# A change to a kernel

A Trainium2 kernel in raw Bass. Each change is traced through the code before it is run; then its result is given, and at the end why.

## The inputs

From the reference program:

~~~python
kernel_name = 'mk_prb_d2_jaxref_r8_4517a7'
~~~

The reference program's inputs, by name, type and shape:

~~~text
L0_attn_h: float32 [16, 256, 128]
L0_attn_Wqvk: float32 [128, 384]
L0_attn_Wo: float32 [128, 128]
L0_ffn_router_w: float32 [8, 128]
L0_ffn_router_b: float32 [8]
L0_ffn_W: float32 [8, 128, 256]
L0_ffn_V: float32 [8, 128, 256]
L0_ffn_W_out: float32 [8, 256, 128]
L1_attn_Wq: float32 [8, 16, 16]
L1_attn_Wk: float32 [8, 16, 16]
L1_attn_Wv: float32 [8, 16, 16]
L1_attn_W1: float32 [128, 128]
L1_attn_W2: float32 [128, 128]
L1_attn_gn_w: float32 [128]
L1_attn_gn_b: float32 [128]
L1_ffn_Wr: float32 [128, 8]
L1_ffn_br: float32 [8]
L1_ffn_W1: float32 [8, 128, 512]
L1_ffn_b1: float32 [8, 512]
L1_ffn_W2: float32 [8, 512, 128]
L1_ffn_b2: float32 [8, 128]
~~~

## The kernel

This version passes the check below. Parts that the changes do not touch are left out, as marked.

~~~python
from contextlib import ExitStack
import concourse.bass as bass
from concourse import mybir
F32 = mybir.dt.float32
F32R = mybir.dt.float32r
BF16 = mybir.dt.bfloat16
U32 = mybir.dt.uint32
ALU = mybir.AluOpType
ACT = mybir.ActivationFunctionType
AX = mybir.AxisListType
ds = bass.ds
P = 128
B, S, D = 16, 256, 128
N = B * S
NT = N // P
TB = S // P
EPS = 1e-5
H0, HD0 = 16, 8
H1, HD1 = 8, 16
E = 8
# ... lines 21 to 26 left out
CLEARS = 8
# ... lines 28 to 44 left out
PROJ1 = 2 * P + E
UNITS = E * FC
AHEAD = 3
def build(nc, a, out):
    ctx = ExitStack()
    with ctx:
        def sb(name, shape, dt=F32, where=ctx):
            return where.enter_context(nc.sbuf_tensor(name, shape, dt))
        def sem(name):
            return ctx.enter_context(nc.semaphore(name))
# ... lines 55 to 62 left out
        y_tok = dram("y_tok", [2 * N, D])
# ... lines 64 to 66 left out
        before = sb("before", [P, P], BF16)
        ones_h = sb("ones_h", [P, P], BF16)
        moments = sb("moments", [P, NT, 2])
        var = sb("var", [P, NT])
        std = sb("std", [P, NT])
        rstd = sb("rstd", [P, NT])
        shift = sb("shift", [P, NT])
        w1_raw = sb("w1_raw", [P, 2 * P + PROJ1])
        w1_qk = [sb(f"w1_qk_{i}", [P, 2 * P]) for i in ("hi", "lo")]
# ... lines 76 to 82 stand in the diff
        eps = sb("eps", [P, 1])
        warm = sb("warm", [P, 1])
        rb1_s = sb("rb1_s", [P, H1])
        gates = sb("gates", [P, NT, E])
        pick_p = sb("pick_p", [P, 2, NT])
        era = ExitStack()
        y_top = sb("y_top", [P, NT, D], where=era)
        v_all = sb("v_all", [P, NT, H0 + 1, HD0], where=era)
        logits0 = sb("logits0", [P, NT, E], where=era)
        w_q = sb("w_q", [P, P], where=era)
        w_k = sb("w_k", [P, P], where=era)
        w_vr = sb("w_vr", [P, D + E], where=era)
        rb0 = sb("rb0", [P, E], where=era)
        w_o = sb("w_o", [P, D], where=era)
# ... lines 97 to 141 left out
        era = ExitStack()
        x_hl = sb("x_hl", [P, 2, N], where=era)
        gT = sb("gT", [P, 2 * P], where=era)
        w1_h = sb("w1_h", [P, E, FH1], where=era)
        w1_l = sb("w1_l", [P, E, FH1], where=era)
        w_raw = sb("w_raw", [P, 2, FH1], where=era)
        w1_first = sb("w1_first", [P, FH1], where=era)
# ... lines 149 to 155 stand in the diff
            p1 = sb("p1", [P, NT, E], where=part)
            p1_s = sb("p1_s", [P, 3, NT], where=part)
            p1_x = sb("p1_x", [P, 2, NT, E], where=part)
# ... lines 159 to 165 stand in the diff
            with ExitStack() as sub:
                sc = sb("sc", [P, 2, 3, 512], where=sub)
                v1_ring = sb("v1_ring", [P, 2, TB, H1, HD1], where=sub)
                o1_ring = sb("o1_ring", [P, 2, S], where=sub)
                ret = sb("ret", [P, 4, TB, D], where=sub)
                sq = sb("sq", [P, 2, TB, D], where=sub)
                ss1, sd1, rs1 = (sb(n, [P, 2, TB, H1], where=sub) for n in ("ss1", "sd1", "rs1"))
                z = sb("z", [P, 2, TB, D], where=sub)
                zT = sb("zT", [P, 2, S], where=sub)
                at1_ring = sb("at1_ring", [P, 2, TB, D], where=sub)
        with ExitStack() as part:
            acc = sb("acc", [P, BLK], where=part)
# ... lines 178 to 184 left out
        ps = ctx.enter_context(nc.psum_tensor("ps", [P, 8, 512], F32))
        x_in = [sem(f"x_in{c}") for c in range(len(ARRIVE) - 1)]
        w_in, late_in, experts_in = sem("w_in"), sem("late_in"), sem("experts_in")
# ... lines 188 to 194 left out
        xn_ready = sem("xn_ready")
        xn_second = sem("xn_second")
        kept = [sem(f"kept{v}") for v in range(4)]
        tr_done = sem("tr_done")
# ... lines 199 to 220 left out
        x1_half = sem("x1_half")
        xh_put, xl_put = sem("xh_put"), sem("xl_put")
        p1_mm = sem("p1_mm")
# ... lines 224 to 230 stand in the diff
        ss_done, sd_done, z_a, z_b, z_done, zt_mm, zt_put = (
            sem(n) for n in ("ss_done", "sd_done", "z_a", "z_b", "z_done", "zt_mm", "zt_put"))
        gates_done, gt_mm, gt_put, gates_out = (
# ... lines 234 to 240 left out
        CREDIT = 2
        credits = [qk_res, qk_lo, v_mm, v_put, xl_put, qk1_scaled, qk1_res, qk1_lo, p1_mm, lg1_put]
        block = ctx.enter_context(nc.Block())
        def num(g): return g[0] * RING + g[1]
# ... lines 245 to 247 left out
        def known(g): return isinstance(g[0], int)
# ... lines 249 to 261 left out
        def half_ring(g, after):
            return (g[1] - after) // 2 % 2
# ... lines 264 to 271 left out
        def wait_kept(eng, times):
            for v in range(4):
                eng.wait_ge(kept[v], times * 16 * B // 4)
# ... lines 275 to 280 left out
        def r32(ap):
            return ap.bitcast(F32R)
        def run_sequences(eng, step, peel=0):
            for b in range(peel):
                step(b, b % 4)
            with eng.Fori(peel // 4, B // 4 - 1) as ii:
                for v in range(4):
                    step(ii * 4 + v, v)
            for b in range(B - 4, B):
                step(b, b % 4)
        def filled(b, v, each):
            return b // 4 * each if isinstance(b, int) else (b - v) * (each // 4)
        def more(b, k):
            return not isinstance(b, int) or b + k < B
        def ps_t1(u): return ps[:, u, 0:S]
        def ps_qk1(u): return ps[:, 2 + u, :]
        def ps_p1(u, t): return ps[:, 4 + 2 * u + t, 0:PROJ1]
        def p1_both(u): return ps[:, 4 + 2 * u:6 + 2 * u, 0:PROJ1]
# ... lines 299 to 302 left out
        ps_zt = ps[:, 7, S:2 * S]
# ... lines 304 to 323 left out
        def _(sp):
# ... lines 325 to 327 left out
            for dst, name in ((tables[:, :, :], "tables"), (rank_e[:, :, :], "rank_e"), (places[:, :], "places"), (w_o[:, :], "w_o"),
                              (w1_raw[:, :], "w1_raw"), (upto[:, :], "upto"), (w2_a[:, :], "w2_a"), (gn_w[:, :], "gn_w"),
                              (gn_b[:, :], "gn_b"), (rb1[:, :], "rb1"), (b2[:, :], "b2")):
                sp.dma_start(dst, a[name]).then_inc(late_in, 16)
            def keep_parts(b, v):
                sp.wait_ge(qk_lo, b + 1 + CREDIT)
                sp.dma_start(qk_parts[ds(b, 1)].rearrange("o c i p t -> p (o c i) t"), qk_p[:, v, :, :, :].rearrange("p c i t -> p (c i) t"))\
                  .then_inc(qk_stored[v], 16)
            def load_pair(b, half, r):
                rows = 3 * HD0
# ... lines 338 to 341 left out
                for j in range(3):
                    sp.dma_start(q_st[j * rows:(j + 1) * rows, r, :, :].rearrange("p h t -> p (h t)"), src).then_inc(stack_in[r], 16)
            def keep_xn(b, v):
                sp.wait_ge(xn_ready, (b + 1) * TB)
                sp.dma_start(x_rows[ds(b * S, S)].rearrange("(t p) d -> p t d", p=P), xn_ring[:, v, :, :]).then_inc(kept[v], 16)
# ... lines 347 to 380 left out
            def clear(c):
                rows = y_tok.rearrange("(p r) d -> p (r d)", p=P).rearrange("p (c n k) -> p c n k", c=CLEARS, k=512)
                sp.dma_start(rows[:, c], zero[:, :].unsqueeze(1).broadcast_to([P, 2 * N * D // P // CLEARS // 512, 512])).then_inc(cleared, 16)
# ... lines 384 to 408 left out
            sp.dma_start(gam[:, :, :], a["gam"]).then_inc(late_in, 16)
# ... lines 410 to 413 left out
            for u in range(2):
                load_raw("w1_e", u, u)
            def keep_parts1(b, v):
                sp.wait_ge(qk1_lo, b + 1 + CREDIT)
                sp.dma_start(qk_parts[ds(b, 1)].rearrange("o c i p t -> p (o c i) t"), qk1_p[:, v, :, :, :].rearrange("p c i t -> p (c i) t"))\
                  .then_inc(qk1_stored[v], 16)
            def keep_x(b, v):
                sp.wait_ge(xl_put, b + 1 + CREDIT)
                sp.dma_start(x_hl[:, :, ds(b * S, S)], xr[:, v, :, :]).then_inc(kept[v], 16)
            for b in range(2):
                keep_x(b, b)
            qk1_rows = qk_parts.rearrange("b c i (d h) t -> b c (i d) (h t)", d=HD1)
            def load_sequence(b, r, loaded):
                load_queries(b, r, loaded)
                load_keys(b, r, loaded)
            def load_queries(b, r, loaded):
                rows = 3 * HD1
                src = qk1_rows[ds(b, 1), 0].rearrange("o (i d) c -> (o d) i c", d=HD1)
                for j, parts in enumerate((3, 3, 2)):
                    sp.dma_start(q1_st[j * rows:j * rows + parts * HD1, ds(r, 1), :, :].rearrange("p o h t -> p (o h t)"),
                                 src[:, 0:parts, :]).then_inc(loaded, 16)
            def load_keys(b, r, loaded):
                rows = 3 * HD1
                for first, end, parts in ((0, 2, 3), (2, 3, 2)):
                    src = qk1_rows[ds(b, 1), 1, first * HD1:end * HD1].rearrange("o d c -> (o d) c")
                    n = (end - first) * HD1
                    sp.dma_start(k1_st[first * rows:first * rows + n * parts, ds(r, 1), :, :].rearrange("p o h t -> p (o h t)"),
                                 src.unsqueeze(1).broadcast_to([n, parts, H1 * S])).then_inc(loaded, 16)
            def keep1(b, v):
                if more(b, 2):
                    keep_x(b + 2, (v + 2) % 4)
                keep_parts1(b, v)
            for b in range(4):
                if b == 2:
                    for n in range(2):
                        sp.wait_ge(qk1_stored[n], 32)
                        load_sequence(n, n, stack1_in[n])
                keep1(b, b)
            load_first(0)
            with sp.Fori(1, B // 4 - 1) as ii:
                for v in range(4):
                    keep1(ii * 4 + v, v)
            for b in range(B - 4, B):
                keep1(b, b % 4)
                for n, after in ((2, B - 4), (3, B - 1)):
                    if b == after:
                        sp.wait_ge(qk1_stored[n], 32)
                        load_sequence(n, n, stack1_in[n])
            for v in range(4):
                sp.wait_ge(qk1_stored[v], 16 * (B // 4 + 1))
# ... lines 464 to 487 left out
            def load_gate(j, e):
                sp.dma_start(gate_b[:, e, :], gate_rows[e:e + 1, ds(j * BLK, BLK)].broadcast_to([P, BLK])).then_inc(gate_in[e], 16)
# ... lines 490 to 512 left out
        def _(pool):
            for s in credits:
                pool.sem_inc(s, CREDIT)
# ... lines 516 to 524 left out
            def low0(b, v):
                pool.wait_ge(qk_mid, b + 1)
                nc.gpsimd.tensor_tensor(qk_p[:, v, :, 2, :], qk_rest[:, v % 2, :, :], qk_p[:, v, :, 1, :], ALU.subtract).then_inc(qk_lo, 1)
            def middle_parts(b, v):
                pool.wait_ge(qk_res, b + 1 + CREDIT)
# ... lines 530 to 539 left out
            pool.wait_ge(v_put, B + CREDIT)
            for u in range(2):
                put_values(u, u)
            def mark_tiles():
                pool.wait_ge(tiles_marked, 1)
                nc.gpsimd.tensor_tensor(of_tile[:, :, 0, :], in_tile[:, :, :],
                                        places[:, P + 2 * NT:].unsqueeze(2).broadcast_to([P, 2 * NT, ST]), ALU.mult).then_inc(tiles_known, 1)
                nc.gpsimd.tensor_tensor(of_tile[:, :, 1, :], in_tile[:, :, :],
                                        places[:, P:P + 2 * NT].unsqueeze(2).broadcast_to([P, 2 * NT, ST]), ALU.mult).then_inc(tiles_known, 1)
            def collect(first, end):
                for c in range(first, end):
                    pool.indirect_dma_start(out=xg[:, c, :], out_offset=None, in_=x_rows,
                                            in_offset=bass.IndirectOffsetOnAxis(ap=tok_in[:, c:c + 1], axis=0)).then_inc(expert_rows, 16)
# ... lines 553 to 557 left out
            for b in range(B - 2):
# ... lines 559 to 565 left out
                if b in (2, 3):
                    collect((b - 2) * ST // 2, (b - 1) * ST // 2)
                if b == MIDDLE * RING // GPB0 - 1:
# ... lines 569 to 586 stand in the diff
                pool.wait_ge(first_in, e * 16 + 16)
                nc.gpsimd.tensor_tensor(w_raw[:, v, :], w_raw[:, v, :], w1_first[:, :], ALU.subtract).then_inc(centred, 1)
            for b in range(3, 5):
                values(b, b % 2)
            centre(0, 0)
            def step(b, u, e):
                if not isinstance(b, int) or b == 3:
                    pool.wait_ge(pv1_done, b * 2 + 2)
                    values(b + 2, u % 2)
                if more(b, -1) and (not isinstance(b, int) or b >= 1):
                    pool.wait_ge(z_a, b)
                    tiles = z[:, 1 - u % 2, :, :]
                    nc.gpsimd.tensor_tensor(tiles, tiles, gn_w[:, :].unsqueeze(1).broadcast_to([P, TB, D]), ALU.mult).then_inc(z_b, 1)
                    pool.wait_ge(z_b, b)
                    nc.gpsimd.tensor_tensor(tiles, tiles, sg[:, ds((b - 1) * TB, TB), :], ALU.add).then_inc(z_done, 1)
                if u % 2 == 1 and more(b, 1):
                    centre(e + 1, 1 - u // 2)
                if u % 2 == 0 and more(b, 0):
                    pool.wait_ge(w1_hi, e + 1)
                    nc.gpsimd.tensor_tensor(r32(w1_l[:, ds(e, 1), :].rearrange("p o f -> p (o f)")), w_raw[:, u // 2, :],
                                            w1_h[:, ds(e, 1), :].rearrange("p o f -> p (o f)"), ALU.subtract).then_inc(w1_lo, 1)
            def put_ones():
                nc.gpsimd.memset(x_hl[0:1, 0, :], 1.0).then_inc(ones_put, 1)
                nc.gpsimd.memset(x_hl[0:1, 1, :], 0.0).then_inc(ones_put, 1)
            def low_w2(e):
                pool.wait_ge(w2_hi, e + 1)
                nc.gpsimd.tensor_tensor(r32(w2_l[:, e, :]), w_raw[:, e % 2, :], w2_h[:, e, :], ALU.subtract).then_inc(w2_lo, 1)
# ... lines 614 to 617 left out
            with pool.Fori(1, 3) as ii:
                for u in range(4):
                    step(ii * 4 + u, u, ii * 2 + u // 2)
                    tiles = ds((ii * 4 + (u - 4)) * (NT // PARTS), NT // PARTS)
                    nc.gpsimd.tensor_tensor(order[:, tiles, :, :], order[:, tiles, :, :],
                                            p1[:, tiles, :].unsqueeze(2).broadcast_to([P, NT // PARTS, E, E]), ALU.mult).then_inc(gates_done, 1)
# ... lines 624 to 627 left out
            def add_expert(j, e):
                pool.wait_ge(yv, j * E + e + 1)
                if e:
                    if e > 1:
                        pool.wait_ge(summed, j * (E - 1) + e - 1)
                    nc.gpsimd.tensor_tensor(acc[:, :], acc[:, :], yt[:, e % 2, :], ALU.add).then_inc(summed, 1)
# ... lines 634 to 643 left out
        def _(act):
            for dst, name in ((ident[:, :], "ident"), (w_q[:, :], "w_q"), (w_k[:, :], "w_k"), (w_vr[:, :], "w_vr"), (rb0[:, :], "rb0")):
                act.dma_start(dst, a[name]).then_inc(w_in, 16)
            def deviation(b, v):
                act.wait_ge(moments_done, (b + 1) * TB)
                nc.scalar.activation(std[:, v * TB:(v + 1) * TB], mom0[:, v, :, 1], ACT.Sqrt, bias=eps[:, 0:1]).then_inc(std_ready, 1)
            def normalise0(b, v):
                act.wait_ge(rstd_ready, 2 * b + 2)
                for t in range(TB):
                    n = v * TB + t
                    nc.scalar.activation(xn_ring[:, v, t, :], x[:, ds(b * TB + t, 1), :].rearrange("p o c -> p (o c)"), ACT.Identity,
                                         bias=shift[:, n:n + 1], scale=rstd[:, n:n + 1]).then_inc(xn_ready, 1)
            def parts0(b, v):
# ... lines 657 to 660 left out
                act.wait_ge(qk_stored[v], filled(b, v, 16) + 16)
                nc.scalar.activation(qk_p[:, v, :, 0, :], ps_qk(u).rearrange("p (c t) -> p c t", c=2), ACT.Copy).then_inc(qk_hi, 1)
                act.wait_ge(v_mm, b + 1 + CREDIT)
                nc.scalar.activation(v_all[:, ds(b * TB, TB), :, :].rearrange("p t h d -> p t (h d)"),
                                     ps_v(u), ACT.Copy).then_inc(v_put, 1)
                if more(b, 3):
                    if not isinstance(b, int) or b >= 1:
                        act.wait_ge(tr_done, b)
                        act.wait_ge(kept[(v + 3) % 4], filled(b + 3, (v + 3) % 4, 16))
# ... lines 670 to 678 left out
            def negate_max(g):
# ... lines 680 to 682 left out
                nc.scalar.activation(m_neg[:, at(g, 4), :], ps_m, ACT.Copy, scale=-1.0).then_inc(mneg_done, 1)
            def evacuate(g):
# ... lines 685 to 687 left out
                nc.scalar.activation(o_ring[:, at(g, 2), :], ps_o, ACT.Copy).then_inc(o_evac, 1)
            def put_heads0(b, u):
# ... lines 690 to 692 left out
                nc.scalar.activation(wvn[:, u, :], ps_wv, ACT.Copy).then_inc(wvn_done, 1)
            wait_kept(act, 1)
            act.wait_ge(qk_lo, B + CREDIT)
# ... lines 696 to 713 left out
            def middle():
                for c in range(SLOTS // 512):
                    act.wait_ge(xgt_mm, c + 1)
                    nc.scalar.activation(xgT[:, c * 512:(c + 1) * 512], ps[:, c, :], ACT.Copy).then_inc(xgt_put, 1)
# ... lines 718 to 726 left out
            def put_down(e):
                act.wait_ge(down_mm, e + 1)
                nc.scalar.activation(y_sb[:, 2 * e:2 * e + 2, :].rearrange("p c d -> p (c d)"), ps[:, 4 + e % 2, 0:2 * D], ACT.Copy)\
                  .then_inc(y_put, 1)
            run_slots(act, G0, slot, middle, peel=2, tail=TAIL0)
            def deviation1(n, tiles):
# ... lines 733 to 747 stand in the diff
                act.wait_ge(kept[v], filled(b, v, 16) + 16 * B // 4)
                nc.scalar.activation(r32(xr[:, v, 0, :]), ps_t1(v % 2), ACT.Copy).then_inc(xh_put, 1)
# ... lines 750 to 768 stand in the diff
            normalise(1, 1)
            high_x(0, 0)
            normalise(2, 0)
            high_x(1, 1)
            def step1(b, v):
                parts(b, v)
                if isinstance(b, int) and b == 3:
# ... lines 776 to 782 stand in the diff
                if known_block(j) != 0 or m >= 4:
                    act.wait_ge(y_mm, n - 3)
                nc.scalar.activation(r32(f_h[:, m % 4, :]), ps[:, m % 4, :], ACT.Relu).then_inc(f_hi, 1)
            def put_heads(g):
                heads = ps_r1.rearrange("p (t h r) -> p t h r", t=TB, h=GH)[:, :, :, 0:HD1]
# ... lines 788 to 799 left out
                nc.scalar.activation(sq[:, u, :, g[1] % 2 * GH * HD1:(g[1] % 2 + 1) * GH * HD1]
                                     .rearrange("p t (h d) -> p t h d", h=GH), heads, ACT.Square).then_inc(ret_put, 1)
            def evacuate1(g):
                act.wait_ge(pv1_done, num(g) + 1)
                if past(g, 2):
# ... lines 805 to 810 stand in the diff
                    for v in range(3):
                        act.wait_ge(kept[v], 2 * 16 * B // 4)
                    act.wait_ge(qk1_lo, B + CREDIT)
                b = due(g, 5)
                if b is not None:
                    act.wait_ge(ss_done, b + 1)
                    if past(g, 9):
                        act.wait_ge(rden_done, b - 1)
                    nc.scalar.activation(sd1[:, half_ring(g, 5), :, :], ss1[:, half_ring(g, 5), :, :], ACT.Sqrt,
                                         bias=eps[:, 0:1], scale=1.0 / HD1).then_inc(sd_done, 1)
                if within(g, G1):
# ... lines 822 to 824 left out
                    nc.scalar.activation(sc[:, u, 2, :], ps_sc(u, 2), ACT.Copy).then_inc(copied, 1)
# ... lines 826 to 831 left out
                if b is not None:
# ... lines 833 to 835 left out
                    nc.scalar.activation(at1_ring[:, half_ring(g, 8), :, :].rearrange("p t c -> p (t c)"), ps_at1, ACT.Copy).then_inc(at_put, 1)
                if known(g) and num(g) == GATES:
                    act.wait_ge(gt_mm, 1)
                    nc.scalar.activation(gT[:, :], ps_at1, ACT.Copy).then_inc(gt_put, 1)
                if past(g, 2) and within(plus(g, -2), G1):
                    put_heads(plus(g, -2))
                b = due(g, 7)
                if b is not None:
# ... lines 844 to 850 stand in the diff
                    nc.scalar.activation(r32(w1_h[:, ds(e, 1), :].rearrange("p o f -> p (o f)")), w_raw[:, v, :], ACT.Copy).then_inc(w1_hi, 1)
                if known(g) and 0 <= num(g) - G1 - 2 < AHEAD:
                    hidden_unit(0, num(g) - G1 - 2)
# ... lines 854 to 859 left out
        def _(dve):
# ... lines 861 to 866 left out
            def scale_of(b, v):
                some = slice(v * TB, (v + 1) * TB)
                dve.wait_ge(std_ready, b + 1)
                if not isinstance(b, int) or b >= 4:
                    dve.wait_ge(xn_ready, b * TB - 3 * TB)
                nc.vector.reciprocal(rstd[:, some], std[:, some]).then_inc(rstd_ready, 1)
                dve.wait_ge(rstd_ready, 2 * b + 1)
                nc.vector.scalar_tensor_tensor(out=shift[:, some], in0=mom0[:, v, :, 0], scalar=-1.0, in1=rstd[:, some],
                                               op0=ALU.mult, op1=ALU.mult).then_inc(rstd_ready, 1)
            def turn_x(b, u):
                dve.wait_ge(tr_done, b + 1)
# ... lines 878 to 884 left out
            def parts0(b, v):
# ... lines 886 to 899 left out
                if isinstance(b, int) and b == B - 4:
                    dve.wait_ge(late_in, 11 * 16)
# ... lines 902 to 916 left out
            step = [0]
            def then(instruction):
                step[0] += 1
                instruction.then_inc(routed, 1)
                dve.wait_ge(routed, step[0])
            by_expert = [P, NT, E]
            dve.wait_ge(v_put, B + CREDIT)
# ... lines 924 to 933 left out
            def pick_first(c):
# ... lines 935 to 938 left out
                if c:
                    nc.vector.tensor_tensor(chosen[:, :, :], picked[:, 0, :, :], picked[:, 1, :, :], ALU.add).then_inc(counted, 1)
                    nc.vector.tensor_tensor(r_s[:, 0, 0, :], r_s[:, 3, 0, :], r_s[:, 2, 0, :], ALU.subtract).then_inc(pick_d, 1)
# ... lines 942 to 1062 left out
            def divide(g):
# ... lines 1064 to 1070 left out
                nc.vector.tensor_tensor(wv_tok[:, u, :, k * GH * HD0:(k + 1) * GH * HD0].rearrange("p t (h d) -> p t h d", h=GH),
                                        heads[:, :, :, 0:HD0], rden[:, at(g, 2), :, :].unsqueeze(3).broadcast_to([P, TB, GH, HD0]), ALU.mult).then_inc(wv_put, 1)
            def add_attention(b):
# ... lines 1074 to 1077 left out
                nc.vector.tensor_tensor(tiles, tiles, ps_wv.rearrange("p (t c) -> p t c", t=TB), ALU.add).then_inc(x_attn, 1)
            def add_expert(k, u, c):
# ... lines 1080 to 1085 left out
                for v in range(NT // 8):
                    tile = ds(k * (NT // 8) + v, 1)
                    row = x[:, tile, :].rearrange("p o c -> p (o c)")
                    nc.vector.scalar_tensor_tensor(out=row, in0=(y_top, y_more)[c][:, tile, :].rearrange("p o c -> p (o c)"),
                                                   scalar=pick_p[:, c, tile], in1=row, op0=ALU.mult, op1=ALU.add).then_inc(x1_half, 1)
# ... lines 1091 to 1096 left out
            def middle():
                for e in range(E):
# ... lines 1099 to 1101 left out
                    nc.vector.tensor_tensor(act_t[:, :, :].rearrange("p c t -> p (c t)"), ps[:, 2 + e % 2, :],
                                            act_s[:, :, :].rearrange("p c t -> p (c t)"), ALU.mult).then_inc(gate_s, 1)
# ... lines 1104 to 1106 left out
                    nc.vector.tensor_tensor(act_g[:, e % 2, :, :].rearrange("p c t -> p (c t)"), ps[:, e % 2, :],
                                            act_t[:, :, :].rearrange("p c t -> p (c t)"), ALU.mult).then_inc(gated, 1)
# ... lines 1109 to 1112 left out
                    if e == 4:
                        split_layer1(w1_p, w1_raw[:, 2 * P:])
            run_slots(dve, G0, slot, middle, peel=2, tail=TAIL0)
            def shift_of(n, tiles):
                dve.wait_ge(std_ready, B + n)
                nc.vector.reciprocal(rstd[:, tiles], std[:, tiles]).then_inc(rstd_ready, 1)
                dve.wait_ge(rstd_ready, 2 * B + 2 * n - 1)
# ... lines 1120 to 1158 stand in the diff
                parts(b, v)
                if isinstance(b, int) and b == 3:
                    shift_of(2, LATE)
            run_sequences(dve, step1, peel=4)
            rest1(B - 1, 3)
            dve.wait_ge(qk1_res, B + CREDIT)
            def slot(g, late=False):
                u = at(g, 2)
                if known(g) and num(g) == 1:
                    for v in range(2):
                        dve.wait_ge(kept[v], 2 * 16 * B // 4)
                if within(g, G1):
                    dve.wait_ge(s1_done, num(g) + 1)
                    if past(g, 2):
                        dve.wait_ge(pv1_done, num(g) - 1)
                    nc.vector.tensor_tensor(sc[:, u, 0:2, :].rearrange("p c (h t) -> p (c h) t", h=GH),
                                            ps[:, 3 * u:3 * u + 2, :].rearrange("p c (h t) -> p (c h) t", h=GH),
                                            upto[:, :].unsqueeze(1).broadcast_to([P, 2 * GH, P]), ALU.mult).then_inc(masked, 1)
                b, v = due(g, 4), half_ring(g, 4)
# ... lines 1178 to 1184 left out
                if b is not None:
# ... lines 1186 to 1191 left out
                    nc.vector.tensor_tensor(z[:, v, :, :].rearrange("p t (h d) -> p t h d", h=H1),
                                            ret[:, (g[1] - 5) // 2 % 4, :, :].rearrange("p t (h d) -> p t h d", h=H1),
                                            rs1[:, v, :, :].unsqueeze(3).broadcast_to([P, TB, H1, HD1]), ALU.mult).then_inc(z_a, 1)
                b, v = due(g, 8), half_ring(g, 8)
                if b is not None:
                    dve.wait_ge(at_put, b + 1)
                    tiles = x[:, ds(b * TB, TB), :]
                    nc.vector.tensor_tensor(tiles, tiles, at1_ring[:, v, :, :], ALU.add).then_inc(x_attn, 1)
# ... lines 1200 to 1214 left out
                    split_unit(0, 0)
                if known(g) and num(g) == G1 + 5:
                    split_unit(0, 1)
# ... lines 1218 to 1223 stand in the diff
            def normalise_probs():
                dve.wait_ge(pick_e, 2)
                then(nc.vector.tensor_reduce(p1_s[:, 1, :], p1_x[:, 1, :, :], AX.X, ALU.add))
                then(nc.vector.reciprocal(p1_s[:, 2, :], p1_s[:, 1, :]))
                then(nc.vector.tensor_tensor(p1[:, :, :], p1_x[:, 1, :, :], p1_s[:, 2, :].unsqueeze(2).broadcast_to(by_expert), ALU.mult))
            def split_weights(e):
                dve.wait_ge(raw_in[e % 2], E // 2 * 16 + e // 2 * 16 + 16)
                nc.vector.tensor_copy(r32(w2_h[:, e, :]), w_raw[:, e % 2, :]).then_inc(w2_hi, 1)
            def split_unit(j, m):
                n = j * UNITS + m
                dve.wait_ge(f_hi, n + 1)
                nc.vector.scalar_tensor_tensor(out=r32(f_l[:, m % 4, :]), in0=ps[:, m % 4, :], scalar=0.0, in1=f_h[:, m % 4, :],
                                               op0=ALU.max, op1=ALU.subtract).then_inc(f_lo, 1)
# ... lines 1237 to 1248 left out
            def keep_experts():
# ... lines 1250 to 1252 left out
                nc.vector.tensor_tensor(gates[:, :, :], up_to, p1[:, :, :], ALU.mult).then_inc(gates_done, 1)
            run_slots(dve, G1, slot, tail=TAIL1)
            def gate_expert(j, e):
# ... lines 1256 to 1264 left out
                nc.vector.scalar_tensor_tensor(out=acc[:, :] if e == 0 else yt[:, e % 2, :], in0=ps[:, 4 + e % 2, :], scalar=b2[:, e:e + 1],
                                               in1=gate_b[:, e, :], op0=ALU.add, op1=ALU.mult).then_inc(yv, 1)
            def finish(j):
                dve.wait_ge(acc_turned, j + 1)
                tiles = x[:, ds(j * TPB, TPB), :]
                nc.vector.tensor_tensor(tiles, tiles, ps[:, 6, :].rearrange("p (t c) -> p t c", t=TPB), ALU.add).then_inc(x2_done, 1)
# ... lines 1271 to 1287 left out
            nc.vector.tensor_tensor(acc[:, :], acc[:, :], yt[:, (E - 1) % 2, :], ALU.add).then_inc(summed, 1)
            finish(NB - 1)
        @block.tensor
        def _(pe):
            def transposes0(b, v):
                pe.wait_ge(xn_ready, (b + 1) * TB)
                for t in range(TB):
                    last = nc.tensor.transpose(ps_t(v % 2)[:, t * P:(t + 1) * P], xn_ring[:, v, t, :], ident[:, :])
                last.then_inc(tr_done, 1)
# ... lines 1297 to 1475 left out
                        up(e + 1)
                    down(e)
                pe.wait_ge(y_put, E)
# ... lines 1479 to 1486 stand in the diff
                last.then_inc(tr_done, 1)
            def three(dst, lhs, rhs):
                for k, (i, j) in enumerate(((0, 0), (1, 0), (0, 1))):
                    last = nc.tensor.matmul(dst, r32(lhs[i]), r32(rhs[j]), start=(k == 0), stop=(k == 2))
                return last
            def products(b, v):
# ... lines 1493 to 1499 stand in the diff
                pe.wait_ge(lg1_put, b + 1)
                for t in range(TB):
                    last = three(ps_p1(u, t), [x_[:, t * P:(t + 1) * P] for x_ in rhs], [w[:, :] for w in w1_p])
                last.then_inc(p1_mm, 1)
            pe.wait_ge(consts_ready, 7)
            transposes(0, 0)
            transposes(1, 1)
            def step(b, v):
                products(b, v)
                if more(b, 2):
                    transposes(b + 2, v % 2)
            run_sequences(pe, step, peel=4)
            def scores1(g):
                r, u = at(g, RING), at(g, 2)
# ... lines 1514 to 1519 stand in the diff
                for c, (k, q) in enumerate(((1, 1), (0, 0), (0, 1))):
                    for h in range(GH):
# ... lines 1522 to 1524 left out
            def weigh1(g, projected=None):
# ... lines 1526 to 1528 left out
                if known(g) and num(g) == 0:
                    pe.wait_ge(lg1_put, B + CREDIT)
# ... lines 1531 to 1537 stand in the diff
                    pe.wait_ge(at_put, projected + 1)
                for h in range(GH):
                    nc.tensor.matmul(ps_o1[32 * h:32 * h + HD1, :].rearrange("p (c t) -> p c t", c=2), value(0, half * GH + h),
                                     sc[:, at(g, 2), 1:3, h * P:(h + 1) * P], start=True, stop=False, skip_group_check=True)
                for h in range(GH):
                    last = nc.tensor.matmul(ps_o1[32 * h:32 * h + HD1, P:S], value(1, half * GH + h),
                                            sc[:, at(g, 2), 0, h * P:(h + 1) * P], start=False, stop=True, skip_group_check=True)
# ... lines 1545 to 1552 left out
            pe.wait_ge(lg1_put, B + CREDIT)
            def hidden(j, m):
# ... lines 1555 to 1563 left out
                three(ps[:, m % 4, :], [w[:, e, c * P:(c + 1) * P] for w in (w1_h, w1_l)],
                      [x_hl[:, i, ds(j * BLK, BLK)] for i in range(2)]).then_inc(h_mm, 1)
            def slot(g, late=False):
# ... lines 1567 to 1574 left out
                if b is not None:
                    pe.wait_ge(o1_evac, G1 if not within(plus(g, -2), G1) else num(g) - 1)
                    pe.wait_ge(zt_put, b + 1)
# ... lines 1578 to 1604 left out
                if b is not None:
                    pe.wait_ge(zt_put, b + 1)
# ... lines 1607 to 1652 left out
def prepare(inputs, np):
# ... lines 1654 to 1662 left out
    gam = np.stack([np.tile(gamma[:, None] ** k, (HD1, 1)) for k in (place[None, :], -place[None, :])], axis=1)
    def rows(v):
        return np.ascontiguousarray(np.broadcast_to(v, (P,) + v.shape))
    def by_depth(w, heads):
        return np.ascontiguousarray(w.reshape(P, heads, -1).transpose(0, 2, 1).reshape(P, P))
    def diagonal(w):
        m = np.zeros((H1, HD1, H1, HD1), np.float32)
        for h in range(H1):
            m[h, :, h, :] = w[h]
        return m.reshape(P, P)
    qvk = i["L0_attn_Wqvk"]
    return {
# ... lines 1675 to 1678 left out
        "w_q": by_depth(qvk[:, 0:D], H0),
        "w_k": by_depth(qvk[:, 2 * D:3 * D], H0),
        "w_vr": np.concatenate([qvk[:, D:2 * D], i["L0_ffn_router_w"].T], axis=1),
        "w_o": i["L0_attn_Wo"],
        "rb0": rows(i["L0_ffn_router_b"]),
        "places": np.concatenate([rows(at), rows(np.arange(2 * NT)), at[:, None] + 1], axis=1).astype(np.float32),
        "rank_e": rows(np.stack([ex, E - ex]).astype(np.float32)),
# ... lines 1686 to 1695 stand in the diff
        "w1_first": np.concatenate([np.zeros((1, E, FH1), np.float32), np.broadcast_to(i["L1_ffn_W1"][:, 0], (P - 1, E, FH1))], axis=0),
        "w2_e": np.ascontiguousarray(i["L1_ffn_W2"].reshape(E, FC, P, D).transpose(2, 0, 1, 3).reshape(P, E, FC * D)),
        "b2": np.ascontiguousarray(i["L1_ffn_b2"].T),
    }
~~~

## The check

Each version is built for the chip and then run in the instruction-level simulator with its race detector on. The run must end, and the outputs must be finite and agree with the reference within bounds. A version can fail by a data race, a semaphore race, a deadlock, NaN or inf, wrong values, a read of memory that it has not written, or a refusal by the build. The simulator fills memory that was never written with NaN and refuses most reads of bytes that still belong to an earlier tile.

## Change 1, to the kernel above

~~~diff
--- before.py
+++ after.py
@@ -76,7 +76,7 @@
         w1_p = [sb(f"w1_p_{i}", [P, PROJ1]) for i in ("hi", "lo")]
         w2_a = sb("w2_a", [P, D])
         gn_w = sb("gn_w", [P, D])
-        gn_b = sb("gn_b", [P, D])
+        gn_b = sb("gn_b", [P, 1])
         rb1 = sb("rb1", [P, E])
         b2 = sb("b2", [P, E])
         rank_e = sb("rank_e", [P, 2, E])
@@ -149,7 +149,7 @@
         with ExitStack() as part:
             logits1 = sb("logits1", [P, NT, E], where=part)
             gam = sb("gam", [P, 2, S], where=part)
-            v1 = sb("v1", [P, NT, H1, HD1], where=part)
+            v1 = sb("v1", [P, NT, D + E], where=part)
             sg = sb("sg", [P, NT, D], where=part)
             q1_st = sb("q1_st", [P, PAIRS, H1, S], BF16, where=part)
             k1_st = sb("k1_st", [P, PAIRS, H1, S], BF16, where=part)
@@ -159,7 +159,6 @@
             order = sb("order", [P, NT, E, E], where=part)
             with ExitStack() as sub:
                 xn1_ring = sb("xn1_ring", [P, 2, TB, D], where=sub)
-                qk1_s = sb("qk1_s", [P, 2, 2, S], where=sub)
                 xr = sb("xr", [P, 4, 2, S], where=sub)
                 qk1_rest = sb("qk1_rest", [P, 2, 2, S], where=sub)
                 qk1_p = sb("qk1_p", [P, 4, 2, 3, S], BF16, where=sub)
@@ -224,7 +223,7 @@
         qk1_mm, qk1_scaled, qk1_hi, qk1_res, qk1_mid, qk1_lo = (
             sem(n) for n in ("qk1_mm", "qk1_scaled", "qk1_hi", "qk1_res", "qk1_mid", "qk1_lo"))
         qk1_stored = [sem(f"qk1_stored{v}") for v in range(4)]
-        sg_put, lg1_put, sg_done = (sem(n) for n in ("sg_put", "lg1_put", "sg_done"))
+        sg_put, lg1_put = sem("sg_put"), sem("lg1_put")
         stack1_in = [sem(f"stack1_in{r}") for r in range(PAIRS)]
         s1_done, masked, copied, v1_here, pv1_done, o1_evac, turned1, ret_put = (
             sem(n) for n in ("s1_done", "masked", "copied", "v1_here", "pv1_done", "o1_evac", "turned1", "ret_put"))
@@ -569,18 +568,20 @@
                     pool.wait_ge(cleared, CLEARS * 16)
                     for e in range(E):
                         give_back(e)
-            def last_parts(b, v):
-                u = v % 2
+            def low1(b, v):
                 pool.wait_ge(qk1_mid, b + 1)
-                nc.gpsimd.tensor_tensor(qk1_p[:, v, :, 2, :], qk1_rest[:, u, :, :], qk1_p[:, v, :, 1, :], ALU.subtract).then_inc(qk1_lo, 1)
-                pool.wait_ge(sg_put, b + 1)
-                nc.gpsimd.tensor_tensor(sg[:, ds(b * TB, TB), :], sg[:, ds(b * TB, TB), :],
-                                        gn_b[:, :].unsqueeze(1).broadcast_to([P, TB, D]), ALU.add).then_inc(sg_done, 1)
-            run_sequences(pool, last_parts)
+                nc.gpsimd.tensor_tensor(qk1_p[:, v, :, 2, :], qk1_rest[:, v % 2, :, :], qk1_p[:, v, :, 1, :], ALU.subtract).then_inc(qk1_lo, 1)
+            def middle_parts1(b, v):
+                pool.wait_ge(qk1_res, b + 1 + CREDIT)
+                if not isinstance(b, int) or b >= 1:
+                    low1(b - 1, (v - 1) % 4)
+                nc.gpsimd.tensor_copy(qk1_p[:, v, :, 1, :], qk1_rest[:, v % 2, :, :]).then_inc(qk1_mid, 1)
+            run_sequences(pool, middle_parts1, peel=4)
+            low1(B - 1, 3)
             def values(b, u):
-                nc.gpsimd.tensor_copy(v1_ring[:, u, :, :, :], v1[:, ds(b * TB, TB), :, :]).then_inc(v1_here, 1)
+                nc.gpsimd.tensor_copy(v1_ring[:, u, :, :, :].rearrange("p t h d -> p t (h d)"), v1[:, ds(b * TB, TB), 0:D]).then_inc(v1_here, 1)
             pool.wait_ge(lg1_put, B + CREDIT)
-            pool.wait_ge(sg_done, B)
+            pool.wait_ge(sg_put, B)
             wait_kept(pool, 2)
             def centre(e, v):
                 pool.wait_ge(raw_in[v], e // 2 * 16 + 16 if isinstance(e, int) else (e - v) * 8 + 16)
@@ -733,15 +734,13 @@
                 act.wait_ge(var_ready, n)
                 nc.scalar.activation(std[:, tiles], var[:, tiles], ACT.Sqrt).then_inc(std_ready, 1)
             deviation1(1, EARLY)
-            def middle_parts1(b, v):
-                act.wait_ge(qk1_res, b + 1 + CREDIT)
-                nc.scalar.activation(qk1_p[:, v, :, 1, :], qk1_rest[:, v % 2, :, :], ACT.Copy).then_inc(qk1_mid, 1)
             def normalise(b, u):
                 if not isinstance(b, int) or b >= 7:
                     act.wait_ge(rstd_ready, 2 * B + 4)
-                t = b * TB + 1
-                nc.scalar.activation(xn1_ring[:, u, 1, :], x[:, ds(t, 1), :].rearrange("p o c -> p (o c)"), ACT.Identity,
-                                     bias=shift[:, ds(t, 1)], scale=rstd[:, ds(t, 1)]).then_inc(xn_second, 1)
+                for t in range(TB):
+                    n = b * TB + t
+                    nc.scalar.activation(xn1_ring[:, u, t, :], x[:, ds(n, 1), :].rearrange("p o c -> p (o c)"), ACT.Identity,
+                                         bias=shift[:, ds(n, 1)], scale=rstd[:, ds(n, 1)]).then_inc(xn_second, 1)
             def high_x(b, v):
                 act.wait_ge(tr_done, B + b + 1)
                 act.wait_ge(p1_mm, b + 1)
@@ -750,19 +749,17 @@
             def parts(b, v):
                 u = v % 2
                 act.wait_ge(p1_mm, b + 1 + CREDIT)
-                nc.scalar.activation(sg[:, ds(b * TB, TB), :], p1_both(u)[:, :, D:2 * D], ACT.Silu).then_inc(sg_put, 1)
+                nc.scalar.activation(sg[:, ds(b * TB, TB), :], p1_both(u)[:, :, D + E:PROJ1], ACT.Silu).then_inc(sg_put, 1)
                 if isinstance(b, int) and b == 3:
                     deviation1(2, LATE)
                 act.wait_ge(qk1_scaled, b + 1 + CREDIT)
                 act.wait_ge(qk1_stored[v], filled(b, v, 16) + 16)
-                nc.scalar.activation(qk1_p[:, v, :, 0, :], qk1_s[:, u, :, :], ACT.Copy).then_inc(qk1_hi, 1)
+                nc.scalar.activation(qk1_p[:, v, :, 0, :], ps_qk1(u).rearrange("p (c t) -> p c t", c=2), ACT.Copy).then_inc(qk1_hi, 1)
                 if more(b, 2):
                     high_x(b + 2, (v + 2) % 4)
                 if more(b, 3):
                     act.wait_ge(tr_done, B + b + 2)
                     normalise(b + 3, 1 - u)
-                if not isinstance(b, int) or b >= 1:
-                    middle_parts1(b - 1, (v - 1) % 4)
             act.wait_ge(rstd_ready, 2 * B + 2)
             act.wait_ge(wo_mm, B)
             normalise(0, 0)
@@ -776,7 +773,6 @@
                     act.wait_ge(std_ready, B + 2)
                     nc.scalar.activation(warm[:, :], std[:, 0:1], ACT.Silu)
             run_sequences(act, step1, peel=4)
-            middle_parts1(B - 1, 3)
             def hidden_unit(j, m):
                 n = j * UNITS + m
                 act.wait_ge(h_mm, n + 1)
@@ -805,6 +801,7 @@
                     act.wait_ge(turned1, num(g) - 1)
                 nc.scalar.activation(o1_ring[:, at(g, 2), :], ps_o1, ACT.Copy).then_inc(o1_evac, 1)
             act.wait_ge(lg1_put, B + CREDIT)
+            act.wait_ge(late_in, 11 * 16)
             def slot(g, late=False):
                 u = at(g, 2)
                 if known(g) and num(g) == 1:
@@ -844,7 +841,7 @@
                     act.wait_ge(zt_mm, b + 1)
                     if past(g, 11):
                         act.wait_ge(wo_mm, B + b - 1)
-                    nc.scalar.activation(zT[:, half_ring(g, 7), :], ps_zt, ACT.Copy).then_inc(zt_put, 1)
+                    nc.scalar.activation(zT[:, half_ring(g, 7), :], ps_zt, ACT.Identity, bias=gn_b[:, 0:1]).then_inc(zt_put, 1)
                 if g[1] % 4 == 2 and within(g, G1):
                     e, v = div(g, 4), g[1] // 4 % 2
                     act.wait_ge(centred, e + 1)
@@ -1120,39 +1117,26 @@
                 nc.vector.scalar_tensor_tensor(out=shift[:, tiles], in0=moments[:, tiles, 0], scalar=-1.0, in1=rstd[:, tiles],
                                                op0=ALU.mult, op1=ALU.mult).then_inc(rstd_ready, 1)
             shift_of(1, EARLY)
-            def normalise(b, u):
-                t = b * TB
-                nc.vector.tensor_scalar(xn1_ring[:, u, 0, :], x[:, ds(t, 1), :].rearrange("p o c -> p (o c)"),
-                                        moments[:, ds(t, 1), 0], rstd[:, ds(t, 1)], ALU.subtract, ALU.mult).then_inc(xn_ready, 1)
             def low_x(b, v):
                 dve.wait_ge(xh_put, b + 1)
                 nc.vector.tensor_tensor(r32(xr[:, v, 1, :]), ps_t1(v % 2), xr[:, v, 0, :], ALU.subtract).then_inc(xl_put, 1)
             dve.wait_ge(wo_mm, B)
-            normalise(0, 0)
-            normalise(1, 1)
-            dve.wait_ge(tr_done, B + 1)
-            normalise(2, 0)
             low_x(0, 0)
             low_x(1, 1)
             dve.wait_ge(late_in, 12 * 16)
             def rest1(b, v):
                 dve.wait_ge(qk1_hi, b + 1)
                 dve.wait_ge(qk1_lo, b + 1)
-                nc.vector.tensor_tensor(qk1_rest[:, v % 2, :, :], qk1_s[:, v % 2, :, :], qk1_p[:, v, :, 0, :], ALU.subtract).then_inc(qk1_res, 1)
+                nc.vector.tensor_tensor(qk1_rest[:, v % 2, :, :], ps_qk1(v % 2).rearrange("p (c t) -> p c t", c=2), qk1_p[:, v, :, 0, :], ALU.subtract).then_inc(qk1_res, 1)
             def parts(b, v):
                 u = v % 2
                 dve.wait_ge(qk1_mm, b + 1)
-                dve.wait_ge(qk1_res, b + 1)
-                nc.vector.tensor_tensor(qk1_s[:, u, :, :], ps_qk1(u).rearrange("p (c t) -> p c t", c=2), gam[:, :, :], ALU.mult).then_inc(qk1_scaled, 1)
+                scaled = ps_qk1(u).rearrange("p (c t) -> p c t", c=2)
+                nc.vector.tensor_tensor(scaled, scaled, gam[:, :, :], ALU.mult).then_inc(qk1_scaled, 1)
                 if not isinstance(b, int) or b >= 1:
                     rest1(b - 1, (v - 1) % 4)
                 dve.wait_ge(sg_put, b + 1)
-                nc.vector.tensor_copy(v1[:, ds(b * TB, TB), :, :].rearrange("p t h d -> p t (h d)"), p1_both(u)[:, :, 0:D])
-                nc.vector.tensor_tensor(logits1[:, ds(b * TB, TB), :], p1_both(u)[:, :, 2 * D:PROJ1],
-                                        rb1[:, :].unsqueeze(1).broadcast_to([P, TB, E]), ALU.add).then_inc(lg1_put, 1)
-                if more(b, 3):
-                    dve.wait_ge(tr_done, B + b + 2)
-                    normalise(b + 3, 1 - u)
+                nc.vector.tensor_copy(v1[:, ds(b * TB, TB), :], p1_both(u)[:, :, 0:D + E]).then_inc(lg1_put, 1)
                 if more(b, 2):
                     low_x(b + 2, (v + 2) % 4)
             def step1(b, v):
@@ -1218,6 +1202,7 @@
                     split_weights(1)
             def less_max():
                 dve.wait_ge(lg1_put, B + CREDIT)
+                then(nc.vector.tensor_tensor(logits1[:, :, :], v1[:, :, D:D + E], rb1[:, :].unsqueeze(1).broadcast_to(by_expert), ALU.add))
                 then(nc.vector.tensor_reduce(p1_s[:, 0, :], logits1[:, :, :], AX.X, ALU.max))
                 nc.vector.tensor_tensor(p1_x[:, 0, :, :], logits1[:, :, :], p1_s[:, 0, :].unsqueeze(2).broadcast_to(by_expert), ALU.subtract)\
                     .then_inc(pick_d, 1)
@@ -1479,8 +1464,7 @@
             run_slots(pe, G0, slot, middle, peel=2, tail=TAIL0)
             pe.wait_ge(x_attn, B)
             def transposes(b, u):
-                pe.wait_ge(xn_ready, B * TB + b + 1)
-                pe.wait_ge(xn_second, b + 1)
+                pe.wait_ge(xn_second, (b + 1) * TB)
                 pe.wait_ge(xl_put, b + 1)
                 for t in range(TB):
                     last = nc.tensor.transpose(ps_t1(u)[:, t * P:(t + 1) * P], xn1_ring[:, u, t, :], ident[:, :])
@@ -1493,7 +1477,7 @@
                 u = v % 2
                 pe.wait_ge(xl_put, b + 1 + CREDIT)
                 rhs = [xr[:, v, i, :] for i in range(2)]
-                pe.wait_ge(qk1_scaled, b + 1)
+                pe.wait_ge(qk1_res, b + 1)
                 for c in range(2):
                     last = three(ps_qk1(u)[:, c * S:(c + 1) * S], [w[:, c * P:(c + 1) * P] for w in w1_qk], rhs)
                 last.then_inc(qk1_mm, 1)
@@ -1514,6 +1498,8 @@
                 qs, ks = (st[:, r // 2, u * GH:(u + 1) * GH, :] for st in (q1_st, k1_st))
                 if r % 2 == 0:
                     pe.wait_ge(stack1_in[r // 2], div(g, RING) * 80 + 80)
+                if known(g) and num(g) < 2:
+                    pe.wait_ge(qk1_res, B - 1 + num(g) + CREDIT)
                 if past(g, 2):
                     pe.wait_ge(masked, num(g) - 1)
                     pe.wait_ge(copied, num(g) - 1)
@@ -1531,7 +1517,7 @@
                 if not known(g):
                     pe.wait_ge(v1_here, div(g, 2) - 2)
                 def value(t, h):
-                    return v1[:, num(g) // 2 * TB + t, h, :] if known(g) else v1_ring[:, u, t, h, :]
+                    return v1[:, num(g) // 2 * TB + t, h * HD1:(h + 1) * HD1] if known(g) else v1_ring[:, u, t, h, :]
                 if past(g, 1):
                     pe.wait_ge(o1_evac, num(g))
                 if projected is not None:
@@ -1686,10 +1672,10 @@
         "w_up": np.ascontiguousarray(np.stack([i["L0_ffn_W"], i["L0_ffn_V"]], axis=1).transpose(2, 0, 1, 3)),
         "w_dn": np.ascontiguousarray(i["L0_ffn_W_out"].reshape(E, 2, P, D).transpose(2, 0, 1, 3)),
         "w1_raw": np.concatenate([by_depth(diagonal(i["L1_attn_Wq"]), H1), by_depth(diagonal(i["L1_attn_Wk"]), H1),
-                                  diagonal(i["L1_attn_Wv"]), i["L1_attn_W1"], i["L1_ffn_Wr"]], axis=1),
+                                  diagonal(i["L1_attn_Wv"]), i["L1_ffn_Wr"], i["L1_attn_W1"]], axis=1),
         "w2_a": i["L1_attn_W2"],
         "gn_w": rows(i["L1_attn_gn_w"]),
-        "gn_b": rows(i["L1_attn_gn_b"]),
+        "gn_b": np.ascontiguousarray(i["L1_attn_gn_b"][:, None]),
         "rb1": rows(i["L1_ffn_br"]),
         "gam": gam.astype(np.float32),
         "w1_e": np.concatenate([i["L1_ffn_b1"][None], i["L1_ffn_W1"].transpose(1, 0, 2)[1:]], axis=0),
~~~

### Trace

1. Hunks in order.
- `gn_b` shrinks from [P, D] to [P, 1].
- `v1` becomes [P, NT, D + E].
- `qk1_s` (first `sub` scope) goes.
- `sg_done` goes.
- Pool: `last_parts` is replaced by `low1` and `middle_parts1`; the `gn_b` add goes; `values` and the final wait change.
- ACT: both tiles are normalised, counted on `xn_second`; the Silu columns move; the high part reads PSUM; the middle part leaves; there is a new `late_in` wait; `zT` takes a bias.
- DVE: `normalise` goes; scaling is in place in PSUM; `rest1` reads PSUM; one copy of D + E columns; the router bias moves to `less_max`.
- PE: `transposes`, `products`, `scores1` waits and `value` change.
- `prepare`: column order, `gn_b` as a column.

2. `gn_b`. The load loop has 11 entries, and `gn_b[:, :]` matches `[:, None]`. ACT's new `late_in` wait of 11*16 follows `lg1_put`, before which DVE has waited for `late_in` 12*16, so the bytes are there. The old value was z*gn_w + (sg + gn_b); the new one adds gn_b after the transpose, where the partition is the channel. An Identity ACTIVATE with a [P, 1] bias computes that. It closes.

3. `v1` and columns. The weights are now Wv 0:128, Wr 128:136, W1 136:264, with PROJ1 = 264. Silu reads `D + E:PROJ1`, which is 128 wide. The copy takes 0:136, `value` takes `h * HD1` within 128, and `less_max` reads D:D+E. The widths agree. `logits1` is written before the reduce through `then`. It closes.

4. PSUM banks 2 and 3 (`ps_qk1`). Is the bank rewritten while still read? `products(b)` waits for `qk1_res` b + 1. With CREDIT 2 that is b - 1 real increments, i.e. rest1(b - 2), the last reader of that bank. ACT's high part waits for `qk1_scaled` b + 3, i.e. this b's scaling, and `rest1` waits for `qk1_hi` b + 1. Engines on the bank are serialised. The last users: scores for g=0 write banks 0 to 2 and wait for B + 1, meaning 15 rests (rest1(14), bank 2). g=1 writes banks 3 to 5 and waits for all 16. It closes.

5. Cyclic waits. At b=0 PE needs `qk1_res` 1 (credit), DVE scales, ACT writes the high part. At b=1 DVE runs rest1(0), needing `qk1_lo` 1 (credit). Pool runs middle(0), then at b=1 runs low1(0) after `qk1_mid` 1. For b=9, rest1(8) needs `qk1_lo` 9, i.e. 7 lows, low1(6), which Pool issues in middle(7) after rest1(7). Rest slot 8 % 2 was last read by low1(6). The tail low1(15) ends it. There is no cycle, and operands on Pool are all SBUF.

6. `xn1_ring`. `transposes(b)` waits for `xn_second` (b + 1)*2, matching two increments per b. ACT writes slot (b + 3) % 2 after `tr_done` B + b + 2, i.e. transposes(b + 1), its last reader. normalise(2, 0) follows high_x(0, 0), which waits for `tr_done` B + 1. It closes.

7. Space. In the first `sub`, the bytes per partition before were `xn1_ring` 2048, `qk1_s` 4096, `xr` 8192, `qk1_rest` 4096, `qk1_p` 12288, total 30720; now 26624. The second `sub` is sc 12288, v1_ring 2048, o1_ring 2048, ret 4096, sq 2048, three of 128, z, zT, at1_ring 2048 each, total 29056. `v1` adds 1024, so the peak is 29056 + 1024 = 30080, below 30720. It fits.

8. The two `sub` scopes reuse the same bytes, so removing `qk1_s` moves what lies under each later buffer. Offsets from the scope's start:
- Before: xn1_ring 0-2048, qk1_s 2048-6144, xr 6144-14336, qk1_rest 14336-18432, qk1_p from 18432.
- After: xn1_ring 0-2048, xr 2048-10240 (v0 2048-4096, v1 4096-6144, v2 6144-8192, v3 8192-10240), qk1_rest 10240-14336, qk1_p 14336-26624.
- sc: u=0 is 0-6144, u=1 is 6144-12288; each u holds three 2048-byte parts.

9. Who reads `xr` last? SP's `keep_x` copies `xr[:, v, :, :]` to `x_hl` and increments `kept[v]`; the last for v0 is b=12, for v1 b=13. After these `kept[v]` reaches 2 * 16 * 4 = 128. In the old layout DVE's g=0 write `sc[:, 0, 0:2, :]` (0-4096) lay over xn1_ring and qk1_s, with no DMA reader. The g=1 write at 6144-10240 lay over xr v0 and v1, exactly what `if known(g) and num(g) == 1: for v in range(2): dve.wait_ge(kept[v], ...)` covers. ACT's third part for u=1 lay over v2, covered by its `range(3)` wait at the same slot.

10. In the new layout DVE at g=0 writes 0-4096, covering all of xr v0, and ACT at g=0 writes `sc[:, 0, 2, :]`, 4096-6144, all of xr v1. Both waits remain at `num(g) == 1`. Does something earlier order the DMA of b=12 before g=0?
- DVE before g=0: `qk1_res` B + CREDIT, then `s1_done` 1. Neither counts `kept`.
- PE's scores1(0): `stack1_in[0]` at 80, filled by load_sequence(0), issued at b == 2, long before keep_x(12); and `qk1_res`.
- ACT's high_x(12) waits for `kept[0]` at 48 + 64 = 112, met by the copies of b = 0, 4, 8, not 12. high_x(13) is the same for v1.
- `qk1_stored` belongs to other DMAs. The Trainium skill's DMA page says completion is not FIFO per issuing engine, so a later DMA on the SP queue proves nothing.
- Pool's `wait_kept(pool, 2)` does wait for 128, but g=0 waits for no Pool increment after it in the printed lines.
PE's slot lines 1567 to 1574 are left out; nothing printed supplies the edge.

11. Is the overlap real in partitions? keep_x reads all 128 partitions and DVE writes all 128. The DMA has probably landed in time, since several sequences pass between, but no happens-before edge exists. The new layout also puts o1_ring over qk1_p v0 (14336-17408), read by keep_parts1(12); its guard is partly in unprinted lines, so that remains secondary.

12. Values and build look right throughout. The first fault met is the unordered pair at g=0: SP's DMA read of `xr[:, 0]` for b=12 against DVE's write of `sc[:, 0, 0:2]`, with ACT's write against the DMA of b=13 beside it. The forecast is a data race reported by the detector. What could still save it is an unprinted wait in PE's slot.

Verdict before the run: it fails with a data race (chance of passing: 12 in 100).

### Result

The version failed with a data race.

~~~text
RaceCondition: Single-core race (core 0)
WRITE(sc) without proper synchronization with prior op READ(xr) that updates kept2 to 128, but this WRITE only waited on kept2 >= 112. The prior op is SDMA packets on HWDGE queue of SP (qSPDynamicHW) engines 0,1,2,3,4,5,6,7,8,9,10,11,12,13,14,15 (#320 on engine 0).
Prior Instruction I-689 :  SP DMACopy wait:S[xl_put]>=17 out=[dt.float32@x_hl_set+3584:[[8192, 128], [4096, 2], [1, 256]]] in=[dt.float32@xr_set+1024:[[2048, 128], [256, 2], [1, 256]]] queue=qSPDynamicHW mode=Copy oob_is_err=True cce_op=AluOpType.bypass single_packet=False ant_dge_precooked=False  update:S[kept2]+=16
Current Instruction I-5223 : DVE TensorTensor wait:S[s1_done]>=2 out=[dt.float32@sc_set+1536:[[3072, 128], [1, 1024]]] in=[dt.float32@ps_set+1536:[[4096, 128], [1, 1024]], dt.float32@upto_set:[[128, 128], [0, 8], [1, 128]]] op=AluOpType.mult  update:S[masked]++1
~~~

## Trying a fix

The READ is `keep_x(14, 2)`: `xl_put` 17 is 14 + 1 + `CREDIT`, and its completion takes `kept2` to 128. The WRITE is DVE's at g=1 (`s1_done` 2), ordered only after 112. Removing `qk1_s` puts `xr` at 2048, so `sc[:, 1, 0:2, :]`, bytes 6144-10240, covers v2 and v3, while DVE waits for `kept` 0 and 1. Step 10 blamed g=0; there `parts(15)` needs `qk1_stored[3]` 64, hence `keep_parts1(11)`, queued behind the reads of v0 and v1. DVE needs all four counts before its first `sc` write. ACT has the same slip: `o1_ring`, `ret` and `sq` now cover `qk1_p` v0 to v2, and no printed ACT wait counts its last stores. Waiting at g=0 in both slots keeps the saved space.

~~~diff
--- before.py
+++ after.py
@@ -805,7 +805,8 @@
             def slot(g, late=False):
                 u = at(g, 2)
-                if known(g) and num(g) == 1:
-                    for v in range(3):
-                        act.wait_ge(kept[v], 2 * 16 * B // 4)
+                if known(g) and num(g) == 0:
+                    wait_kept(act, 2)
+                    for v in range(4):
+                        act.wait_ge(qk1_stored[v], 16 * (B // 4 + 1))
                     act.wait_ge(qk1_lo, B + CREDIT)
                 b = due(g, 5)
@@ -1149,7 +1150,6 @@
             def slot(g, late=False):
                 u = at(g, 2)
-                if known(g) and num(g) == 1:
-                    for v in range(2):
-                        dve.wait_ge(kept[v], 2 * 16 * B // 4)
+                if known(g) and num(g) == 0:
+                    wait_kept(dve, 2)
                 if within(g, G1):
                     dve.wait_ge(s1_done, num(g) + 1)
~~~

Every `kept` reaches 128 before either engine writes `sc`, and every `qk1_stored` reaches 80 before ACT writes over `qk1_p`. SP's printed stores depend on projection work that precedes these slots, so a new cycle is unlikely. The main risk is a second overlap: `v1` grew by 1024 bytes and shifts the buffers behind it, and the later `part` scope, largely unprinted, reuses those bytes. Chance of passing: 77 in 100.

The patched version failed with a data race.

~~~text
RaceCondition: Single-core race (core 0)
WRITE(v1_ring) without proper synchronization with prior op READ(qk1_rest) which is Pool instruction #140, but this WRITE is only synchronized with Pool instructions through #139.
Prior Instruction I-1337 :  PL TensorTensor wait:S[qk1_mid]>=16 out=[dt.bfloat16@qk1_p_set+5120:[[6144, 128], [768, 2], [1, 256]]] in=[dt.float32@qk1_rest_set+512:[[1024, 128], [1, 512]], dt.bfloat16@qk1_p_set+4864:[[6144, 128], [768, 2], [1, 256]]] op=AluOpType.subtract  update:S[qk1_lo]++1
Current Instruction I-1344 :  PL TensorCopy wait:S[kept3]>=128 out=[dt.float32@v1_ring_set+256:[[512, 128], [1, 256]]] in=[dt.float32@v1_set+816:[[4352, 128], [136, 2], [1, 128]]]  update:S[v1_here]++1
~~~

### A second try, on top of the first

The run shows the first cause right: no `sc` pair is reported, and another fault now shows. The READ is `low1(15, 3)` (`qk1_mid` 16), Pool instruction 140, in slot 1 of `qk1_rest`. The WRITE, `values(3, 1)`, is synchronised only through 139. `qk1_rest` moved to 10240-14336, so its slot 1, 12288-14336, is exactly `v1_ring`; formerly xr v3 lay there, guarded by `wait_kept(pool, 2)`. Change 1 also put `low1(B - 1, 3)` last on Pool, and Pool then waits for `lg1_put`, `sg_put` and `kept`, none of which follows that subtraction. Program order alone does not satisfy the check. Pool must count its own `qk1_lo`: `CREDIT` 2 plus 16 lows make 18. One wait before `values` covers both slots of `v1_ring`; ACT already counts it.

~~~diff
--- before.py
+++ after.py
@@ -583,4 +583,5 @@
             pool.wait_ge(lg1_put, B + CREDIT)
             pool.wait_ge(sg_put, B)
+            pool.wait_ge(qk1_lo, B + CREDIT)
             wait_kept(pool, 2)
             def centre(e, v):
~~~

Pool's 16th low brings `qk1_lo` to 18 and has been issued before the wait, so the wait ends and orders every Pool read of `qk1_rest` before `values(3, 1)` and `values(4, 0)`. DVE's z writes follow its own `qk1_res` wait and ACT's ordered stores. The remaining risk is the later `part` scope over the shifted buffers, largely unprinted, and any wrong value not yet reached. Chance of passing: 80 in 100.

The patched version passed the check.

The run shows that the two patches together remove both reported races; the patched version was not run on a chip. The run before it did not by itself show the first cause right: it stopped at Pool's `values(3, 1)`, which waits for the same `kept` counts as DVE's first `sc` write, so the `sc` pair may not have been reached. It adds more order than needed: "DVE needs all four counts before its first `sc` write" is false, since slots 2 and 3 matter from g=1. The first `sc` writes of both engines now come after every copy of `xr`, and ACT's also after every store of `qk1_p`. The `qk1_stored` loop guesses at left-out lines, and no run tested it alone.

## Why change 1 failed

The writes into a buffer that reuses bytes must be ordered after the last readers of the bytes now under them. DVE's `range(2)` wait named the right `xr` slots only while `qk1_s` stood before them; the wait stayed when the layout moved.

In the check, the second fault breaks the same rule within one engine. The check does not count a Pool read as finished by program order alone, and `wait_kept` had covered those bytes while a DMA was their reader. Both Pool instructions start at partition 0 and cover 128 partitions, so each Q7 core reads and then writes only its own 16, and by the Trainium skill's GPSIMD page a core starts the next instruction only when its share of the last is finished. The wait on `qk1_lo` therefore most likely only quiets the check.

On a chip. The first race could do harm: the DMA page makes the completion semaphore the ordering, and an early write would put scores into `x_hl`. How often that would happen is not run.

The trace in hindsight. The verdict was right. Steps 8 and 9 hold, but the pair was wrong.

Step 10's "a later DMA on the SP queue proves nothing" is false here. Within one ring a later packet's write comes after an earlier packet's read, so the full count of a later store that spreads over the same engines orders the copies of sequences 12 and 13. For the same reason "nothing printed supplies the edge" and step 11's "no happens-before edge exists", both said of the g=0 pair, likely do not hold.

Step 12's "unordered pair at g=0" is not what the message names. Step 10 never placed the slot-1 write in the new layout, and no step placed `v1_ring` over `qk1_rest`, where the second race lay.

Step 11's `o1_ring` doubt rested on left-out lines. The patched version adds waits for it, but no run shows whether they were needed.

To carry over. When a buffer is removed from, or resized in, a scope whose bytes a later scope reuses, recompute each overlap and match every semaphore wait to the slots now underneath, for each ring slot and for readers on the writer's own engine. Before calling a DMA's read unordered, follow the later full-count waits of its queue over the same engines.
